# Splitting the per-pair state-times-C product into one GpSimd instruction per state, with the product semaphore, its PE and SP waits and its per-step count rescaled

A Trainium2 kernel in raw Bass, reviewed for correctness before it was run.

## The reference

~~~python
import numpy as np
import jax
import jax.numpy as jnp
def _softmax(x, axis=-1):
    return jax.nn.softmax(x, axis=axis)
def _gelu(x):
    return jax.nn.gelu(x, approximate=True)
def _silu(x):
    return jax.nn.silu(x)
def _sigmoid(x):
    return jax.nn.sigmoid(x)
def _layernorm(x, axis=-1, eps=1e-05):
    m = jnp.mean(x, axis=axis, keepdims=True)
    v = jnp.var(x, axis=axis, keepdims=True)
    return (x - m) / jnp.sqrt(v + eps)
def _scatter_add(tgt, idx, src, axis=0):
    return tgt.at[idx].add(src)
def _segment_sum(src, seg, n):
    return jax.ops.segment_sum(src, seg, n)
kernel_name = 'mk_xattn_seq_d2_seqx_r4_5400b1'
def setup_inputs(seed: int=0):
    np.random.seed(seed)
    _w = jnp.asarray
    def _rec_inputs():
        import jax
        import jax.numpy as jnp
        _rk = jax.random.key(seed)
        x = -0.000929 + 1 * jax.random.normal(jax.random.fold_in(_rk, 1), (16, 512, 256), jnp.float32)
        _lenS = 512 - jax.random.randint(jax.random.fold_in(_rk, 7), (16,), 0, max(1, 512 // 4) + 1, jnp.int32)
        _lenS2 = 64 - jax.random.randint(jax.random.fold_in(_rk, 8), (16,), 0, max(1, 64 // 4) + 1, jnp.int32)
        _ctx_768P = jax.random.normal(jax.random.fold_in(_rk, 11), (16, 16, 192), jnp.float32)
        _ctx_768c = jax.random.dirichlet(jax.random.fold_in(_rk, 511), 0.3 * jnp.ones((16,), jnp.float32), (16, 64))
        _ctx_768t = jnp.einsum('bsk,bkd->bsd', _ctx_768c, _ctx_768P)
        _ctx_768t = _ctx_768t * jax.lax.rsqrt(jnp.mean(jnp.square(_ctx_768t)) + 1e-12) * 0.953939
        ctx_768 = -0.00286756 + 0.998052 * (_ctx_768t + 0.3 * jax.random.normal(jax.random.fold_in(_rk, 611), (16, 64, 192), jnp.float32))
        return (x, ctx_768)
    x, ctx_768 = _rec_inputs()
    def _L0_xattn_setup():
        import jax, jax.numpy as jnp
        import numpy as np
        B_, S_, P_, D_ = (2, 128, 64, 256)
        L_ = 4
        DI_ = 2 * D_
        DS_ = 16
        DC_ = 4
        DR_ = D_ // 16
        PCD_ = 192
        def rmsnorm(x, w, eps=1e-05):
            return x * jax.lax.rsqrt(jnp.mean(x * x, axis=-1, keepdims=True) + eps) * w
        def mamba_block(x, ip_w, cw, cb, xp_w, dtp_w, dtp_b, A_log, Dp, op_w):
            B, S, _ = x.shape
            xz = jnp.einsum('bsd,ed->bse', x, ip_w)
            xi, z = jnp.split(xz, 2, axis=-1)
            xt = xi.transpose(0, 2, 1)
            conv = jax.lax.conv_general_dilated(xt, cw[:, None, :], (1,), [(DC_ - 1, 0)], feature_group_count=DI_) + cb[:, None]
            xi = jax.nn.silu(conv.transpose(0, 2, 1))
            xdbl = jnp.einsum('bse,fe->bsf', xi, xp_w)
            dt, Bm, Cm = jnp.split(xdbl, [DR_, DR_ + DS_], axis=-1)
            dt = jax.nn.softplus(jnp.einsum('bsr,er->bse', dt, dtp_w) + dtp_b)
            A = -jnp.exp(A_log)
            dA = jnp.exp(dt[..., None] * A)
            dBu = dt[..., None] * Bm[:, :, None, :] * xi[..., None]
            def step(h, t):
                da, dbu, c = t
                h = da * h + dbu
                return (h, jnp.einsum('bes,bs->be', h, c))
            h0 = jnp.zeros((B, DI_, DS_), x.dtype)
            _, ys = jax.lax.scan(step, h0, (dA.transpose(1, 0, 2, 3), dBu.transpose(1, 0, 2, 3), Cm.transpose(1, 0, 2)))
            y = ys.transpose(1, 0, 2) + xi * Dp
            y = y * jax.nn.silu(z)
            return jnp.einsum('bse,de->bsd', y, op_w)
        key = jax.random.key(seed)
        ks = jax.random.split(key, 12)
        n = lambda k, s, sc=0.02: jax.random.normal(k, s, dtype=jnp.float32) * sc
        A_log = jnp.log(jnp.broadcast_to(jnp.arange(1, DS_ + 1, dtype=jnp.float32), (L_, DI_, DS_)))
        return {'x': jax.random.normal(ks[0], (B_, S_, D_), dtype=jnp.float32), 'prepend_cond': jax.random.normal(ks[1], (B_, P_, PCD_), dtype=jnp.float32), 'pre_w1': n(ks[2], (PCD_, D_)), 'pre_w2': n(ks[3], (D_, D_)), 'norm_w': jnp.ones((L_, D_), jnp.float32), 'in_proj_w': n(ks[4], (L_, 2 * DI_, D_)), 'conv_w': n(ks[5], (L_, DI_, DC_), 0.1), 'conv_b': jnp.zeros((L_, DI_), jnp.float32), 'x_proj_w': n(ks[6], (L_, DR_ + 2 * DS_, DI_)), 'dt_proj_w': n(ks[7], (L_, DI_, DR_), 0.1), 'dt_proj_b': jax.random.uniform(ks[8], (L_, DI_), jnp.float32, -4.0, -2.0), 'A_log': A_log, 'D_param': jnp.ones((L_, DI_), jnp.float32), 'out_proj_w': n(ks[9], (L_, D_, DI_)), 'final_norm_w': jnp.ones((D_,), jnp.float32)}
    _L0_xattn_all = _L0_xattn_setup()
    _L0_xattn_in = {k: v for k, v in _L0_xattn_all.items() if k in ('pre_w1', 'pre_w2', 'norm_w', 'in_proj_w', 'conv_w', 'conv_b', 'x_proj_w', 'dt_proj_w', 'dt_proj_b', 'A_log', 'D_param', 'out_proj_w', 'final_norm_w')}
    del _L0_xattn_all
    def _L1_xattn_setup():
        import jax, jax.numpy as jnp
        import numpy as np
        DIM1, DIM2, H = (256, 192, 16)
        HID = 4 * DIM1
        EPS = 1e-05
        def layernorm(x, w, b):
            mu = jnp.mean(x, axis=-1, keepdims=True)
            var = jnp.mean((x - mu) ** 2, axis=-1, keepdims=True)
            return (x - mu) * jax.lax.rsqrt(var + EPS) * w + b
        key = jax.random.key(seed)
        ks = jax.random.split(key, 12)
        s1 = 1.0 / np.sqrt(DIM1)
        s2 = 1.0 / np.sqrt(DIM2)
        sh = 1.0 / np.sqrt(HID)
        return {'x': jax.random.normal(ks[0], (4, 256, DIM1), jnp.float32), 'y': jax.random.normal(ks[1], (4, 256, DIM2), jnp.float32), 'ln1_w': jnp.ones((DIM1,), jnp.float32), 'ln1_b': jnp.zeros((DIM1,), jnp.float32), 'ln2_w': jnp.ones((DIM2,), jnp.float32), 'ln2_b': jnp.zeros((DIM2,), jnp.float32), 'ln3_w': jnp.ones((DIM1,), jnp.float32), 'ln3_b': jnp.zeros((DIM1,), jnp.float32), 'Wq': jax.random.uniform(ks[2], (DIM1, DIM1), jnp.float32, -s1, s1), 'Wkv': jax.random.uniform(ks[3], (DIM2, 2 * DIM1), jnp.float32, -s2, s2), 'Wproj': jax.random.uniform(ks[4], (DIM1, DIM1), jnp.float32, -s1, s1), 'bproj': jnp.zeros((DIM1,), jnp.float32), 'W1': jax.random.uniform(ks[5], (DIM1, HID), jnp.float32, -s1, s1), 'b1': jnp.zeros((HID,), jnp.float32), 'W2': jax.random.uniform(ks[6], (HID, DIM1), jnp.float32, -sh, sh), 'b2': jnp.zeros((DIM1,), jnp.float32)}
    _L1_xattn_all = _L1_xattn_setup()
    _L1_xattn_in = {k: v for k, v in _L1_xattn_all.items() if k in ('ln1_w', 'ln1_b', 'ln2_w', 'ln2_b', 'ln3_w', 'ln3_b', 'Wq', 'Wkv', 'Wproj', 'bproj', 'W1', 'b1', 'W2', 'b2')}
    del _L1_xattn_all
    return {'x': x, 'ctx_768': ctx_768, 'L0_xattn_pre_w1': _L0_xattn_in['pre_w1'], 'L0_xattn_pre_w2': _L0_xattn_in['pre_w2'], 'L0_xattn_norm_w': _L0_xattn_in['norm_w'], 'L0_xattn_in_proj_w': _L0_xattn_in['in_proj_w'], 'L0_xattn_conv_w': _L0_xattn_in['conv_w'], 'L0_xattn_conv_b': _L0_xattn_in['conv_b'], 'L0_xattn_x_proj_w': _L0_xattn_in['x_proj_w'], 'L0_xattn_dt_proj_w': _L0_xattn_in['dt_proj_w'], 'L0_xattn_dt_proj_b': _L0_xattn_in['dt_proj_b'], 'L0_xattn_A_log': _L0_xattn_in['A_log'], 'L0_xattn_D_param': _L0_xattn_in['D_param'], 'L0_xattn_out_proj_w': _L0_xattn_in['out_proj_w'], 'L0_xattn_final_norm_w': _L0_xattn_in['final_norm_w'], 'L1_xattn_ln1_w': _L1_xattn_in['ln1_w'], 'L1_xattn_ln1_b': _L1_xattn_in['ln1_b'], 'L1_xattn_ln2_w': _L1_xattn_in['ln2_w'], 'L1_xattn_ln2_b': _L1_xattn_in['ln2_b'], 'L1_xattn_ln3_w': _L1_xattn_in['ln3_w'], 'L1_xattn_ln3_b': _L1_xattn_in['ln3_b'], 'L1_xattn_Wq': _L1_xattn_in['Wq'], 'L1_xattn_Wkv': _L1_xattn_in['Wkv'], 'L1_xattn_Wproj': _L1_xattn_in['Wproj'], 'L1_xattn_bproj': _L1_xattn_in['bproj'], 'L1_xattn_W1': _L1_xattn_in['W1'], 'L1_xattn_b1': _L1_xattn_in['b1'], 'L1_xattn_W2': _L1_xattn_in['W2'], 'L1_xattn_b2': _L1_xattn_in['b2']}
def reference(x, ctx_768, L0_xattn_pre_w1, L0_xattn_pre_w2, L0_xattn_norm_w, L0_xattn_in_proj_w, L0_xattn_conv_w, L0_xattn_conv_b, L0_xattn_x_proj_w, L0_xattn_dt_proj_w, L0_xattn_dt_proj_b, L0_xattn_A_log, L0_xattn_D_param, L0_xattn_out_proj_w, L0_xattn_final_norm_w, L1_xattn_ln1_w, L1_xattn_ln1_b, L1_xattn_ln2_w, L1_xattn_ln2_b, L1_xattn_ln3_w, L1_xattn_ln3_b, L1_xattn_Wq, L1_xattn_Wkv, L1_xattn_Wproj, L1_xattn_bproj, L1_xattn_W1, L1_xattn_b1, L1_xattn_W2, L1_xattn_b2):
    import jax
    import jax.numpy as jnp
    def _L0_xattn_ref(x, prepend_cond, pre_w1, pre_w2, norm_w, in_proj_w, conv_w, conv_b, x_proj_w, dt_proj_w, dt_proj_b, A_log, D_param, out_proj_w, final_norm_w):
        import jax, jax.numpy as jnp
        import numpy as np
        B_, S_, P_, D_ = (2, 128, 64, 256)
        L_ = 4
        DI_ = 2 * D_
        DS_ = 16
        DC_ = 4
        DR_ = D_ // 16
        PCD_ = 192
        def rmsnorm(x, w, eps=1e-05):
            return x * jax.lax.rsqrt(jnp.mean(x * x, axis=-1, keepdims=True) + eps) * w
        def mamba_block(x, ip_w, cw, cb, xp_w, dtp_w, dtp_b, A_log, Dp, op_w):
            B, S, _ = x.shape
            xz = jnp.einsum('bsd,ed->bse', x, ip_w)
            xi, z = jnp.split(xz, 2, axis=-1)
            xt = xi.transpose(0, 2, 1)
            conv = jax.lax.conv_general_dilated(xt, cw[:, None, :], (1,), [(DC_ - 1, 0)], feature_group_count=DI_) + cb[:, None]
            xi = jax.nn.silu(conv.transpose(0, 2, 1))
            xdbl = jnp.einsum('bse,fe->bsf', xi, xp_w)
            dt, Bm, Cm = jnp.split(xdbl, [DR_, DR_ + DS_], axis=-1)
            dt = jax.nn.softplus(jnp.einsum('bsr,er->bse', dt, dtp_w) + dtp_b)
            A = -jnp.exp(A_log)
            dA = jnp.exp(dt[..., None] * A)
            dBu = dt[..., None] * Bm[:, :, None, :] * xi[..., None]
            def step(h, t):
                da, dbu, c = t
                h = da * h + dbu
                return (h, jnp.einsum('bes,bs->be', h, c))
            h0 = jnp.zeros((B, DI_, DS_), x.dtype)
            _, ys = jax.lax.scan(step, h0, (dA.transpose(1, 0, 2, 3), dBu.transpose(1, 0, 2, 3), Cm.transpose(1, 0, 2)))
            y = ys.transpose(1, 0, 2) + xi * Dp
            y = y * jax.nn.silu(z)
            return jnp.einsum('bse,de->bsd', y, op_w)
        p = jax.nn.silu(prepend_cond @ pre_w1) @ pre_w2
        h = jnp.concatenate([p, x], axis=1)
        for l in range(L_):
            h = h + mamba_block(rmsnorm(h, norm_w[l]), in_proj_w[l], conv_w[l], conv_b[l], x_proj_w[l], dt_proj_w[l], dt_proj_b[l], A_log[l], D_param[l], out_proj_w[l])
        h = rmsnorm(h, final_norm_w)
        return h[:, P_:, :]
    def _L1_xattn_ref(x, y, ln1_w, ln1_b, ln2_w, ln2_b, ln3_w, ln3_b, Wq, Wkv, Wproj, bproj, W1, b1, W2, b2):
        import jax, jax.numpy as jnp
        import numpy as np
        DIM1, DIM2, H = (256, 192, 16)
        HID = 4 * DIM1
        EPS = 1e-05
        def layernorm(x, w, b):
            mu = jnp.mean(x, axis=-1, keepdims=True)
            var = jnp.mean((x - mu) ** 2, axis=-1, keepdims=True)
            return (x - mu) * jax.lax.rsqrt(var + EPS) * w + b
        B, N1, C1 = x.shape
        hd = C1 // H
        scale = hd ** (-0.5)
        xn = layernorm(x, ln1_w, ln1_b)
        yn = layernorm(y, ln2_w, ln2_b)
        q = (xn @ Wq).reshape(B, N1, H, hd).transpose(0, 2, 1, 3)
        kv = (yn @ Wkv).reshape(B, y.shape[1], 2, H, hd)
        k = kv[:, :, 0].transpose(0, 2, 1, 3)
        v = kv[:, :, 1].transpose(0, 2, 1, 3)
        attn = jax.nn.softmax(jnp.einsum('bhqd,bhkd->bhqk', q, k) * scale, axis=-1)
        o = jnp.einsum('bhqk,bhkd->bhqd', attn, v).transpose(0, 2, 1, 3).reshape(B, N1, C1)
        x = x + (o @ Wproj + bproj)
        h = jax.nn.gelu(layernorm(x, ln3_w, ln3_b) @ W1 + b1, approximate=False)
        x = x + (h @ W2 + b2)
        return x
    x = _L0_xattn_ref(x, ctx_768, L0_xattn_pre_w1, L0_xattn_pre_w2, L0_xattn_norm_w, L0_xattn_in_proj_w, L0_xattn_conv_w, L0_xattn_conv_b, L0_xattn_x_proj_w, L0_xattn_dt_proj_w, L0_xattn_dt_proj_b, L0_xattn_A_log, L0_xattn_D_param, L0_xattn_out_proj_w, L0_xattn_final_norm_w)
    x = _L1_xattn_ref(x, ctx_768, L1_xattn_ln1_w, L1_xattn_ln1_b, L1_xattn_ln2_w, L1_xattn_ln2_b, L1_xattn_ln3_w, L1_xattn_ln3_b, L1_xattn_Wq, L1_xattn_Wkv, L1_xattn_Wproj, L1_xattn_bproj, L1_xattn_W1, L1_xattn_b1, L1_xattn_W2, L1_xattn_b2)
    return x
_drawn_inputs = setup_inputs
def setup_inputs(seed=0):
    import zlib
    import numpy as np
    out = dict(_drawn_inputs(seed))
    spreads = {'L0_xattn_norm_w': (1.0, 0.6),
     'L0_xattn_conv_b': (0.0, 0.8),
     'L0_xattn_D_param': (1.0, 0.6),
     'L0_xattn_final_norm_w': (1.0, 0.2),
     'L1_xattn_ln1_w': (1.0, 0.6),
     'L1_xattn_ln1_b': (0.0, 2.0),
     'L1_xattn_ln2_w': (1.0, 0.2),
     'L1_xattn_ln2_b': (0.0, 0.278),
     'L1_xattn_ln3_w': (1.0, 0.2),
     'L1_xattn_ln3_b': (0.0, 0.414),
     'L1_xattn_bproj': (0.0, 0.1),
     'L1_xattn_b1': (0.0, 0.1),
     'L1_xattn_b2': (0.0, 0.1)}
    factors = {'L0_xattn_pre_w1': 8.0,
     'L0_xattn_pre_w2': 8.0,
     'L0_xattn_in_proj_w': 5.81,
     'L0_xattn_conv_w': 8.0,
     'L0_xattn_x_proj_w': 8.0,
     'L0_xattn_dt_proj_w': 8.0,
     'L0_xattn_dt_proj_b': 8.0,
     'L0_xattn_A_log': 8.0,
     'L0_xattn_out_proj_w': 5.768}
    for name, (base, spread) in spreads.items():
        noise = np.random.default_rng([zlib.crc32(name.encode()), seed]).standard_normal(out[name].shape)
        drawn = base * np.exp(spread * noise) if base else spread * noise
        out[name] = jnp.asarray(drawn.astype(out[name].dtype))
    for name, factor in factors.items():
        out[name] = (out[name] * factor).astype(out[name].dtype)
    return out
~~~

## The kernel before

This version passed the check below.

Parts that the change does not touch are left out, as marked.

~~~python
import concourse.bass as bass
from concourse import mybir
from contextlib import ExitStack
F32 = mybir.dt.float32
ALU = mybir.AluOpType
ACT = mybir.ActivationFunctionType
AX = mybir.AxisListType
P = 128
B, S, D = 16, 512, 256
LC, DC = 64, 192
L, DI, DS, TAPS, DR = 4, 512, 16, 4, 16
T = 512
KD = D // P
KI = DI // P
SLOTS = 4
BLOCKS = B // SLOTS
HALVES = 2
SEGS = T // LC
G = KI * DS
UNITS = G // 2
CU = DS // 2
Q = 4
QUADS = G // Q
CQ = DS // Q
NB = T // P
RING = 8
SLOTS_H = 12
ZS = 3
XP = 80
B_ROW = 64
HEADS, HD = 16, 16
HID = 4 * D
EPS = 1e-5
NE = KD + KI * TAPS + KI
SAVE = G + KI * (TAPS - 1)
LOG_EXP = "natural_log_exp_and_others"
LOG = "natural_log"
SILU = "silu_and_others"
PRE_BANK = {"dt0": 2, "dt1": 0, "dt2": 2, "dt3": 0, "dxT0": 1, "dxT1": 1, "dxT2": 2, "yt3": 1, "out0": 0, "out1": 2,
            "dxT3": 1, "ms": 1, "xi0": 0, "xi1": 2, "xi2": 1, "xi3": 0, "yt0": 2, "z0": 2, "z1": 1, "z2": 2, "z3": 0,
            "xp": 1, "yt1": 0, "bT": 1, "yt2": 1}
MAIN_BANK = {"xi0": 2, "xi1": 1, "xi2": 2, "xi3": 0, "z0": 1, "z1": 1, "z2": 1, "z3": 2, "dt3": 2, "yt3": 0, "xp": 1,
             "out0": 0, "bT": 1, "yt0": 2, "dt0": 2, "out1": 1, "dxT3": 0, "dt1": 0, "dxT0": 1, "dt2": 0, "ms": 1,
             "dxT1": 2, "yt1": 1, "yt2": 0, "dxT2": 0}
PARTS = {"ms": KD, "xi": KD, "z": KD, "xp": KI, "out": KI}
PRE_PE = {0: [("dxT1", 0)], 2: [("dxT2", 0)], 3: [("yt3", -1)], 4: [("dxT3", 0), ("out0", -1)], 5: [("out1", -1)],
# ... lines 47 to 50 left out
PRE_ACT_FIRST = {2: [("yev3", -1)], 10: [("yev0", 0)], 18: [("yev1", 0)], 26: [("yev2", 0)]}
PRE_ACT = {0: [("ln3", 0)], 1: [("dxT1", 0), ("skip2", 0)], 3: [("dxT2", 0), ("skip3", 0)], 5: [("dxT3", 0)],
# ... lines 53 to 56 left out
PRE_DVE = {1: [("less3", 0), ("ndt3", 0)], 3: [("gate3", -1)], 5: [("res0", -1)], 7: [("res1", -1)],
# ... lines 58 to 63 left out
PRE_POOL = {0: [("dtx2", 0)], 2: [("dtx3", 0)], 28: [("dtx0", 1)], 30: [("dtx1", 1)]}
MAIN_PE = {0: [("xi3", 1)], 2: [("z0", 1)], 4: [("z1", 1)], 5: [("dt3", 0)], 6: [("z2", 1)], 7: [("yt3", -1)],
# ... lines 66 to 71 left out
MAIN_ACT_FIRST = {3: [("yev3", -1)], 11: [("yev0", 0)], 19: [("yev1", 0)], 27: [("yev2", 0)]}
MAIN_ACT = {1: [("xi3", 1)], 3: [("z0", 1)], 5: [("z1", 1)], 6: [("dt3", 0), ("silu_x", 1), ("z2", 1), ("silu_z", 0)],
# ... lines 74 to 77 left out
MAIN_DVE = {1: [("tap12", 1), ("tap20", 1)], 3: [("tap21", 1), ("tap22", 1)], 5: [("tap30", 1), ("tap31", 1), ("tap32", 1)],
# ... lines 79 to 83 left out
MAIN_POOL = {12: [("dtx3", 0)], 18: [("dtx0", 1)], 22: [("dtx1", 1)], 26: [("dtx2", 1)]}
class Phase:
    def __init__(self, steps, slots, before, bk=None):
        self.steps, self.slots, self.before, self.bk = steps, slots, before, bk
        main = bk is not None
        self.bank = MAIN_BANK if main else PRE_BANK
        self.pe_at = MAIN_PE if main else PRE_PE
# ... lines 91 to 93 left out
        for n in range(-2, steps + 1):
            for u in range(UNITS):
                for name, rel in self.pe_at.get(u, []):
                    j = (n + rel, name.split(".")[0])
                    if self.has(n, rel) and j not in self.on_bank:
                        k = self.bank[j[1]]
                        self.on_bank[j] = self.filled[k]
# ... lines 101 to 112 left out
    def main(self):
        return self.bk is not None
PRE_STEPS, MAIN_STEPS = L * HALVES, L * SLOTS
class Count:
    def __init__(self, sem, per, apart=0):
        self.sem, self.per, self.credit = sem, per, 2 * per + apart
# ... lines 119 to 125 left out
def program(nc, xT, ctxT, w_early, ip_x, ip_z, xp_w, dt_w, op_w, a_log, d_par, pre_w1, pre_w2, cst,
            cst_attention, avec, wq, wk, wv, wp, w1, w2, b2, kept, c_rows, out):
    ctx = ExitStack()
    with ctx:
        def sb(name, shape, dt=F32):
            return ctx.enter_context(nc.sbuf_tensor(name, shape, dt))
        def sem(name):
            return ctx.enter_context(nc.semaphore(name))
# ... lines 134 to 142 left out
        ARENA = 47700
        arena = sb("arena", [P, ARENA])
        at = [0]
        def view(*shape):
# ... lines 147 to 156 left out
            return v
        Crep = view(DS, T)
        diagB = view(CQ, NB, P)
        dA = view(RING, T)
        hs = view(SLOTS_H, T)
        xn = view(KD, T)
        xpad = view(2, SEGS * (LC + TAPS - 1))
        xs = view(2, KI, T)
        zs = view(ZS, KI, T)
        xbc = view(2, NB, DS)
        xdbl = view(T)
        u, seen = view(T), view(2, T)
# ... lines 169 to 187 left out
        pw1, pw2 = view(KD, D), view(KD, D)
        assert at[0] <= DS * T
        at[0] = 0
        sq = view(SLOTS, KD, S)
# ... lines 192 to 198 left out
        crs = view(SLOTS * LC)
        cn2 = view(KD, SLOTS, 2 * LC)
        kT = view(KD, SLOTS * LC)
        Kbd = view(SLOTS * KD, 8, LC)
        Vbd = view(SLOTS, 8, 32)
        prob = view(2, 4, 8 * LC)
        mx = view(2, 8)
        den = view(2, 8)
        rden = view(2, 8)
        pT = view(4, S)
        hid = view(2, 8, S)
        otile = view(2, D)
        wq_s, wk_s, wv_s, wp_s = view(KD, D), view(KD, D), view(KD, D), view(KD, D)
        w1_s = view(KD, HID)
        w2_s = view(8, D)
        b2_s = view(D)
        acst = view(424)
        ident, one_row = acst[:, 0:128], acst[0:1, 128:256]
        ones_c = acst[:, 256:384]
        head_mask, v_mask = acst[:, 384:392], acst[:, 392:424]
        ps = ctx.enter_context(nc.psum_tensor("ps", [P, 8, 512], F32))
        input_ps, acc, jobs_ps = ps[:, 0:4, :], ps[:, 4, :], ps[:, 5:8, :]
        cst_loaded, cst_ready = sem("cst_loaded"), sem("cst_ready")
        cst_exp = sem("cst_exp")
        head_loaded, head_done, head_read = sem("head_loaded"), sem("head_done"), sem("head_read")
        h_loaded, ctx_loaded, aw_loaded = sem("h_loaded"), sem("ctx_loaded"), sem("aw_loaded")
        lv_loaded, ipx_loaded, ipz_loaded = sem("lv_loaded"), sem("ipx_loaded"), sem("ipz_loaded")
        xpw_loaded, dtw_loaded, opw_loaded = sem("xpw_loaded"), sem("dtw_loaded"), sem("opw_loaded")
        init_loaded, cinit_loaded, saved = sem("init_loaded"), sem("cinit_loaded"), sem("saved")
        c_stored, c_loaded = sem("c_stored"), [sem(f"c_loaded{k}") for k in range(4)]
        begun, passed = sem("begun"), sem("passed")
        job_done = [sem(f"job_done{k}") for k in range(3)]
        job_read = [sem(f"job_read{k}") for k in range(3)]
        input_ready = Count(sem("input_ready"), QUADS)
        decay = Count(sem("decay_ready"), G)
        state = Count(sem("state_ready"), G)
        kept_state = Count(sem("state_kept"), UNITS)
        prod = Count(sem("product_ready"), UNITS)
        summed = Count(sem("states_summed"), UNITS)
        y_out = Count(sem("y_evicted"), KI)
        normed = Count(sem("norm_scale"), 3)
        xi_out = Count(sem("xi_evicted"), 3 * KI)
        silu_x, silu_z = Count(sem("silu_x_done"), 1), Count(sem("silu_z_done"), 1)
        soft = Count(sem("softplus_parts"), 4 * KI)
        skip = Count(sem("skip_scaled"), KI)
        tapped = Count(sem("taps_done"), 2 * KI, 512)
        maxed = Count(sem("softplus_max"), KI)
        lessened = Count(sem("softplus_less"), KI)
        dtx_ready = Count(sem("dtx_ready"), KI)
        diag_ready = Count(sem("diag_ready"), CQ, 1024)
        counts = [input_ready, decay, state, kept_state, prod, summed, y_out, normed, xi_out, silu_x, silu_z, soft, skip,
                  tapped, maxed, lessened, dtx_ready, diag_ready]
        pre = Phase(PRE_STEPS, HALVES, 0)
        def bank_free(ph, m, name):
            k = ph.bank[name]
            n = ph.on_bank[m, name] + 1
            return n if not ph.main() else ph.bk * ph.filled[k] + (pre.filled[k] + n)
        def await_done(eng, ph, m, name):
            k = ph.bank[name]
            n = ph.on_bank[m, name] + 1
            eng.wait_ge(job_done[k], n if not ph.main() else ph.bk * ph.filled[k] + (pre.filled[k] + n))
        def await_read_of(eng, ph, m, name):
            eng.wait_ge(job_read[ph.bank[name]], bank_free(ph, m, name) + 1)
        def job_bank(ph, name):
            return jobs_ps[:, ph.bank[name], :]
        def read_of(ph, name):
            return job_read[ph.bank[name]]
        jobs = [("ms", b) for b in range(SLOTS)] + [("cmean",)]
        jobs += [("mean", b) for b in range(SLOTS)] + [("cvar",)]
        jobs += [("var", b) for b in range(SLOTS)]
        jobs += [("k", m) for m in range(KD)] + [("v", b) for b in range(SLOTS)]
        jobs += [("q", b, m) for b in range(SLOTS) for m in range(KD)]
        units = [(b, m) for b in range(SLOTS) for m in range(KD)]
        for i, (b, m) in enumerate(units):
            jobs += [("score", b, m, r) for r in range(4)]
# ... lines 274 to 330 left out
                    body(ph, n)
                attend(ph)
        def events(table, ph, n, key):
            return [(n + rel, name) for name, rel in table.get(key, []) if ph.has(n, rel)]
        def place(n, v):
            return (n * UNITS + v) * 2 % SLOTS_H
        def scans(ph, n):
            return 0 <= n < ph.steps
        def ahead(ph, n, v):
            n, v = n + v // UNITS, v % UNITS
            return (n, v) if scans(ph, n) else (None, None)
        block = ctx.enter_context(nc.Block())
        @block.tensor
        def _(pe):
            def make_input(ph, n, w):
                c, quad = w // CQ, w % CQ
                if quad == 0:
                    await_read_of(pe, ph, n, f"dxT{c}")
                if c == 0:
                    pe.wait_ge(diag_ready.sem, diag_ready.at(ph, n, quad + 1))
                pe.wait_ge(state.sem, state.at(ph, n, Q * w))
                for b in range(NB):
                    for r in range(4):
                        rows = slice(32 * r, 32 * r + 32)
                        o = input_ps[:, r, :].rearrange("p (i b s) -> p i b s", b=NB, s=Q)[:, :, b, :]
                        i = nc.tensor.matmul(o, dtxT[rows, c, b, :],
                                             diagB[rows, quad, b, :].rearrange("p (i s) -> p i s", s=Q),
                                             start=True, stop=True)
                i.then_inc(input_ready.sem, 1)
            def sum_pair(ph, n, v):
                c = v // CU
                if v % CU == 0:
                    pe.wait_ge(y_out.sem, y_out.at(ph, n, c))
                    pe.wait_ge(skip.sem, skip.at(ph, n, c + 1))
                    for b in range(NB):
                        nc.tensor.matmul(acc[:, b * P:(b + 1) * P], xs[:, n % 2, c, b * P:(b + 1) * P], eye,
                                         start=b == 0, stop=False, is_transpose=True)
                pe.wait_ge(prod.sem, prod.at(ph, n, v + 1))
                for s in range(2):
                    for b in range(NB):
                        i = nc.tensor.matmul(acc[:, b * P:(b + 1) * P],
                                             hs[:, place(n, v) + s, b * P:(b + 1) * P], eye,
                                             start=False, stop=(v + 1) % CU == 0 and s == 1 and b == NB - 1,
                                             is_transpose=True)
                i.then_inc(summed.sem, 1)
            def job(ph, m, full):
                name, part = full.split(".")[0], full.split(".")[1:]
                parts = range(PARTS.get(name.rstrip("0123"), 1))
                if part:
                    parts = [parts[int(part[0])]]
                o, c, par = job_bank(ph, name), int(name[-1]) if name[-1].isdigit() else 0, m % 2
                if 0 in parts:
                    pe.wait_ge(read_of(ph, name), bank_free(ph, m, name))
                if name == "ms":
                    if 0 in parts:
                        pe.wait_ge(normed.sem, normed.at(ph, m, 1))
                    for k in parts:
                        i = nc.tensor.matmul(o, ones_x, xn[:, k, :], start=k == 0, stop=k == KD - 1)
                elif name[:2] == "xi":
                    if full in ("xi0", "xi0.0"):
                        pe.wait_ge(ipx_loaded, ph.layers(m) * 16)
                        await_read_of(pe, ph, m, "ms")
                    for k in parts:
                        i = nc.tensor.matmul(o, ipx[:, k, c * P:(c + 1) * P], xn[:, k, :], start=k == 0, stop=k == KD - 1)
                elif name[0] == "z":
                    if full in ("z0", "z0.0"):
                        pe.wait_ge(ipz_loaded, ph.layers(m) * 16)
                    for k in parts:
                        i = nc.tensor.matmul(o, ipz[:, k, c * P:(c + 1) * P], xn[:, k, :], start=k == 0, stop=k == KD - 1)
                elif name == "xp":
                    if 0 in parts:
                        pe.wait_ge(xpw_loaded, ph.layers(m) * 16)
                        pe.wait_ge(silu_x.sem, silu_x.at(ph, m, 1))
                    for k in parts:
                        i = nc.tensor.matmul(o[0:XP, :], xpw[:, k, :], xs[:, par, k, :], start=k == 0, stop=k == KI - 1)
                elif name == "bT":
                    await_read_of(pe, ph, m, "xp")
# ... lines 408 to 410 left out
                elif name[:2] == "dt":
                    if c == 0:
                        pe.wait_ge(dtw_loaded, ph.layers(m) * 16)
                        await_read_of(pe, ph, m, "xp")
                    i = nc.tensor.matmul(o, dtw[0:DR + DS + 1, c * P:(c + 1) * P], xdbl[0:DR + DS + 1, :],
                                         start=True, stop=True)
                elif name[:3] == "dxT":
# ... lines 418 to 435 left out
            def body(ph, n):
                for v in range(UNITS):
                    for m, name in events(ph.pe_at, ph, n, v):
                        job(ph, m, name)
                    to, w = ahead(ph, n, v - (3 if ph.main() else 2))
                    if to is not None and (scans(ph, n) or n == ph.steps):
                        sum_pair(ph, to, w)
                    to, w = ahead(ph, n, v + 1)
                    if to is not None and v % 2:
                        make_input(ph, to, w // 2)
            def attention(bk):
# ... lines 447 to 456 left out
                X = [[hT[:, b, k, :] for k in range(KD)] for b in R4]
# ... lines 458 to 560 left out
        def _(act):
            def segments(v):
                return v.rearrange("p (b t) -> p b t", b=SEGS)
            def decay_of(ph, n, g):
                if g % DS == 0:
                    await_read_of(act, ph, n, f"dt{g // DS}")
                act.wait_ge(state.sem, state.at(ph, n, g - RING + 1))
                o, i = dA[:, g % RING, :], dt[:, g // DS, :]
                if not ph.main():
                    o, i = segments(o)[:, :, 1:LC], segments(i)[:, :, 1:LC]
                nc.scalar.activation(o, i, ACT.Exp, scale=rate[:, ph.layer(n), g:g + 1]).then_inc(decay.sem, 1)
            def event(ph, m, name):
                c, par = int(name[-1]) if name[-1].isdigit() else 0, m % 2
                if name[:2] == "ye":
                    act.wait_ge(summed.sem, summed.at(ph, m, (c + 1) * CU))
                    if c > 1:
                        await_done(act, ph, m, f"yt{c - 2}")
# ... lines 578 to 596 left out
                elif name[:2] == "xi":
# ... lines 598 to 602 left out
                    if c == 0:
                        act.wait_ge(lv_loaded, ph.layers(m) * 16)
                        if not ph.main() and m > 1:
                            act.wait_ge(saved, (m - 1) * 16)
                        if ph.main():
# ... lines 608 to 649 left out
                elif name == "bT":
                    act.wait_ge(diag_ready.sem, diag_ready.at(ph, m - 1))
                    await_done(act, ph, m, name)
                    turned = job_bank(ph, name)[:, 0:NB * XP].rearrange("p (b s) -> p b s", b=NB)
                    nc.scalar.activation(xbc[:, par, :, :], turned[:, :, B_ROW:B_ROW + DS], ACT.Copy
                                         ).then_inc(read_of(ph, name), 1)
                elif name[:2] == "dt":
# ... lines 657 to 677 left out
            def body(ph, n):
                for v in range(UNITS):
                    for m, name in events(ph.act_first, ph, n, v):
                        event(ph, m, name)
                    to, w = ahead(ph, n, v + 3)
                    if to is not None:
                        decay_of(ph, to, 2 * w)
                        decay_of(ph, to, 2 * w + 1)
                    for m, name in events(ph.act_at, ph, n, v):
                        event(ph, m, name)
            def begin(ph):
                if not ph.main():
                    for half in range(HALVES):
                        for m in range(KD):
# ... lines 692 to 774 left out
        def _(dve):
            def scan(ph, n, g):
# ... lines 777 to 784 left out
                quad = input_ps.rearrange("p r t -> p (r t)")
                nc.vector.tensor_tensor_scan(hs[:, place(n, v) + g % 2, :], dA[:, g % RING, :], quad[:, g % Q::Q],
                                             init[:, n % 2, g:g + 1] if ph.main() else 0.0, ALU.mult, ALU.add
                                             ).then_inc(state.sem, 1)
            def event(ph, m, name):
                c, par = int(name[-1]) if name[-1].isdigit() else 0, m % 2
                if name[:4] == "norm":
# ... lines 792 to 794 left out
                    i = nc.vector.scalar_tensor_tensor(xn[:, c, :], hT[:, ph.slot(m), c, :], norm_w[:, c:c + 1],
                                                       job_bank(ph, "ms"), ALU.mult, ALU.mult)
                    if c == 1:
                        i.then_inc(read_of(ph, "ms"), 1)
                elif name[:3] == "tap":
# ... lines 800 to 806 left out
                    if k == 2:
                        dve.wait_ge(summed.sem, summed.at(ph, m - 2, c * CU + 1))
                    w = pad[:, k:k + T]
                    if not ph.main():
                        w = pad.rearrange("p (b t) -> p b t", b=SEGS)[:, :, k:k + LC]
                        o, acc_c = (x.rearrange("p (b t) -> p b t", b=SEGS) for x in (o, acc_c))
                    i = nc.vector.scalar_tensor_tensor(o, w, taps[:, c, k:k + 1], acc_c, ALU.mult, ALU.add)
                    i.then_inc(tapped.sem if k < 2 else read_of(ph, f"xi{c}"), 1)
                elif name[0] == "q":
                    dve.wait_ge(soft.sem, soft.at(ph, m, 4 * c + 2))
                    dve.wait_ge(decay.sem, decay.at(ph, m - 1, (c + 1) * DS))
                    nc.vector.scalar_tensor_tensor(dt[:, c, :], job_bank(ph, f"dt{c}"), 0.0, u, ALU.max, ALU.add
                                                   ).then_inc(maxed.sem, 1)
# ... lines 820 to 829 left out
                elif name[:4] == "gate":
                    dve.wait_ge(silu_z.sem, silu_z.at(ph, m, 1))
                    await_done(dve, ph, m, f"yt{c}")
                    nc.vector.tensor_tensor(zs[:, m % ZS, c, :], job_bank(ph, f"yt{c}"), zs[:, m % ZS, c, :], ALU.mult
                                            ).then_inc(read_of(ph, f"yt{c}"), 1)
                else:
# ... lines 836 to 839 left out
            def body(ph, n):
                for v in range(UNITS):
                    for s in range(2):
                        if scans(ph, n):
# ... lines 844 to 856 left out
            def attend(ph):
                bk = ph.bk
                X = [[hT[:, b, k, :] for k in range(KD)] for b in R4]
# ... lines 860 to 864 left out
                for b in R4:
                    v = hT[:, b, :, :]
                    nc.vector.tensor_tensor(sq[:, b, :, :], v, v, ALU.mult).then_inc(av.sem, 1)
                done(f"sq{SLOTS - 1}")
                for b in R4:
                    dve.wait_ge(asc.sem, asc.upto(bk, f"rs{b}"))
                    for k in range(KD):
                        nc.vector.scalar_tensor_tensor(X[b][k], X[b][k], fin_w[:, k:k + 1], rs[:, b, :],
                                                       ALU.mult, ALU.mult).then_inc(av.sem, 1)
                dve.wait_ge(ctx_loaded, bk * 48 + 48)
                await_job(dve, bk, ("cmean",))
# ... lines 876 to 881 left out
                for k in range(KD):
                    nc.vector.tensor_tensor(csq[kp(k), k, :], cc[kp(k), k, :], cc[kp(k), k, :], ALU.mult
                                            ).then_inc(av.sem, 1)
                def centre(job, b, first):
# ... lines 886 to 890 left out
                    await_read(dve, bk, (job, b))
                    nc.vector.tensor_tensor(sq[:, b, :, :], xna[:, b, :, :], xna[:, b, :, :], ALU.mult
                                            ).then_inc(av.sem, 1)
                def scaled(b, w, rname):
                    dve.wait_ge(asc.sem, asc.upto(bk, f"{rname}{b}"))
                    for k in range(KD):
                        nc.vector.scalar_tensor_tensor(xna[:, b, k, :], xna[:, b, k, :], w[:, k:k + 1],
                                                       rs[:, b, :], ALU.mult, ALU.mult).then_inc(av.sem, 1)
                done(f"fin{SLOTS - 1}{KD - 1}")
                for b in R4:
                    centre("mean", b, "cen")
                dve.wait_ge(asc.sem, asc.upto(bk, "crs"))
                for k in range(KD):
                    nc.vector.scalar_tensor_tensor(cc[kp(k), k, :], cc[kp(k), k, :], ln2_w[kp(k), k:k + 1],
                                                   crs[kp(k), :], ALU.mult, ALU.mult).then_inc(av.sem, 1)
                done(f"csq_{SLOTS - 1}")
                for b in R4:
                    scaled(b, ln1_w, "rv")
                for b in R4:
                    j = ("v", b)
                    await_job(dve, bk, j)
                    nc.vector.tensor_tensor(Vbd[:, b, :, :], abank(j)[:, 0:D].rearrange("p (a d) -> p a d", d=32),
                                            v_mask.unsqueeze(1).broadcast_to([P, 8, 32]), ALU.mult
                                            ).then_inc(read_sem(j), 1)
                for b, m in units:
                    await_read(dve, bk, ("k", m))
                    nc.vector.tensor_tensor(Kbd[:, KD * b + m, :, :],
                                            kT[:, m, b * LC:(b + 1) * LC].unsqueeze(1).broadcast_to([P, 8, LC]),
                                            head_mask.unsqueeze(2).broadcast_to([P, 8, LC]), ALU.mult
                                            ).then_inc(av.sem, 1)
                def normaliser(i):
# ... lines 922 to 943 left out
                normaliser(len(tiles) - 1)
                for b in R4:
                    for m in range(KD):
                        j = ("proj", b, m)
                        await_job(dve, bk, j)
                        nc.vector.scalar_tensor_tensor(X[b][m], abank(j), bproj[:, m:m + 1], X[b][m],
                                                       ALU.add, ALU.add).then_inc(read_sem(j), 1)
                for b in R4:
                    centre("mean3", b, "den")
                done(f"dsq{SLOTS - 1}")
                for b in R4:
                    scaled(b, ln3_w, "r3")
                for b in R4:
                    for r in range(4):
                        j = ("down", b, r)
                        dve.wait_ge(stored[r % 2], bk * 128 + (b * 2 + r // 2) * 16 + 16)
                        await_job(dve, bk, j)
                        nc.vector.tensor_copy(otile[:, r % 2, :], abank(j)[:, 0:D]).then_inc(read_sem(j), 1)
            dve.wait_ge(cst_exp, 1)
            for s in counts:
                nc.vector.sem_inc(s.sem, s.credit)
            for s in job_read + aread + [av.sem, asc.sem, apl.sem]:
                nc.vector.sem_inc(s, 1)
            for s in stored:
                nc.vector.sem_inc(s, 16)
            nc.vector.sem_inc(cst_ready, 1)
            walk(dve, begin, body, attend)
        @block.gpsimd
        def _(pool):
            def keep(ph, n, v):
                pool.wait_ge(state.sem, state.at(ph, n, 2 * v + 2))
                if v == 0 and n > 1:
                    pool.wait_ge(saved, (n - 1) * 16)
                a = place(n, v)
                nc.gpsimd.tensor_copy(save[:, n % 2, :].rearrange("p (b g) -> p g b", b=SEGS)[:, 2 * v:2 * v + 2, :],
                                      hs[:, a:a + 2, LC - 1:T:LC]).then_inc(kept_state.sem, 1)
            def product(ph, n, v):
                pair = v % CU
                if v < CU and v % 2 == 0:
                    pool.wait_ge(c_loaded[v // 2], ph.count(1, n, 1) * 16)
                pool.wait_ge(state.sem, state.at(ph, n, 2 * v + 2))
                if not ph.main():
                    pool.wait_ge(kept_state.sem, kept_state.at(ph, n, v + 1))
                a = place(n, v)
                nc.gpsimd.tensor_tensor(hs[:, a:a + 2, :], hs[:, a:a + 2, :], Crep[:, 2 * pair:2 * pair + 2, :], ALU.mult
                                        ).then_inc(prod.sem, 1)
            def diag(ph, m, quad):
                if quad == 0:
                    await_read_of(pool, ph, m, "bT")
                pool.wait_ge(input_ready.sem, input_ready.at(ph, m - 1, QUADS - CQ + quad + 1))
                shape = [P, NB, 32, Q]
                nc.gpsimd.tensor_tensor(diagB[:, quad, :, :].rearrange("p b (i s) -> p b i s", s=Q),
                                        minus32.unsqueeze(1).unsqueeze(3).broadcast_to(shape),
                                        xbc[:, m % 2, :, Q * quad:Q * quad + Q].unsqueeze(2).broadcast_to(shape),
                                        ALU.mult).then_inc(diag_ready.sem, 1)
            def event(ph, m, name):
                c = int(name[-1])
                await_read_of(pool, ph, m, f"dt{c}")
                if c > 0:
                    await_done(pool, ph, m, f"dxT{c - 1}")
                elif m > 0:
                    await_done(pool, ph, m - 1, "dxT3")
                nc.gpsimd.tensor_tensor(dtx, dt[:, c, :], xs[:, m % 2, c, :], ALU.mult).then_inc(dtx_ready.sem, 1)
            def body(ph, n):
                for v in range(UNITS):
                    if scans(ph, n):
                        if not ph.main():
                            keep(ph, n, v)
                        product(ph, n, v)
                    for m, name in events(ph.pool_at, ph, n, v):
                        event(ph, m, name)
                    if v >= UNITS - CU and v % 2 == 0 and ph.has(n, 1):
                        diag(ph, n + 1, (v - (UNITS - CU)) // 2)
            def attend(ph):
                bk = ph.bk
                for i, (b, m, r) in enumerate(tiles):
                    pool.wait_ge(av.sem, av.upto(bk, f"rec{i}"))
                    v = prob[:, m, r, :].rearrange("p (a k) -> p a k", a=8)
                    nc.gpsimd.tensor_tensor(v, v, rden[:, i % 2, :].unsqueeze(2).broadcast_to([P, 8, LC]),
                                            ALU.mult).then_inc(apl.sem, 1)
            pool.wait_ge(cst_ready, 1)
            walk(pool, lambda ph: None, body, attend)
        @block.sync
        def _(sp):
# ... lines 1028 to 1035 left out
            def body(ph, n):
# ... lines 1037 to 1044 left out
                        sp.sem_inc(passed, 1)
                    slot = bass.ds(ph.bk * SLOTS + ph.slot(n + 2), 1)
                    sp.dma_start(cinit[:, n % 2, :], kept[ph.layer(n + 2), slot, :, G:SAVE].rearrange("a p w -> p (a w)")
                                 ).then_inc(cinit_loaded, 16)
                if m < 0:
                    return
                if 0 <= n < ph.steps - 1 and ph.slot(n) == last:
                    await_done(sp, ph, n, "dt3")
                    sp.dma_start(dtw[0:DR + DS + 1, :], dt_w[ph.layer(m)]).then_inc(dtw_loaded, 16)
                if ph.main() and m < ph.steps:
                    sp.wait_ge(state.sem, state.at(ph, n))
                    sp.sem_inc(passed, 1)
                    slot = bass.ds(ph.bk * SLOTS + ph.slot(m), 1)
                    sp.dma_start(init[:, m % 2, :], kept[ph.layer(m), slot, :, 0:G].rearrange("a p w -> p (a w)")
                                 ).then_inc(init_loaded, 16)
                if 1 <= n < ph.steps and ph.slot(n - 1) == last:
                    await_done(sp, ph, n - 1, "out1")
                    sp.dma_start(opw, rows(op_w[ph.layer(n)])).then_inc(opw_loaded, 16)
                if m < ph.steps:
                    if ph.slot(m) == last and m < ph.steps - 1:
                        lay = ph.layer(m) + 1
                        await_read_of(sp, ph, m, "xi3")
                        sp.dma_start(lv, w_early[lay]).then_inc(lv_loaded, 16)
                        sp.dma_start(ipx, rows(ip_x[lay])).then_inc(ipx_loaded, 16)
                        await_done(sp, ph, m, "xp")
                        sp.dma_start(xpw, rows(xp_w[lay])).then_inc(xpw_loaded, 16)
                        await_done(sp, ph, m, "z3")
                        sp.dma_start(ipz, rows(ip_z[lay])).then_inc(ipz_loaded, 16)
                    if ph.main() or m > 1:
                        for k in range(4):
                            sp.wait_ge(c_loaded[k], ph.count(1, m, -1) * 16)
                        sp.sem_inc(passed, 1)
                    await_read_of(sp, ph, m, "xp")
                    sp.dma_start(c_rows[m % 2], xdbl[DR:DR + DS, :]).then_inc(c_stored, 16)
                    sp.wait_ge(c_stored, ph.count(1, m, 1) * 16)
                    sp.sem_inc(passed, 1)
                    for k in range(4):
                        sp.wait_ge(prod.sem, prod.at(ph, n, UNITS - CU + 2 * k + 2))
                        sp.dma_start(Crep[:, 4 * k:4 * k + 4, :], c_rows[m % 2, 4 * k:4 * k + 4, :].partition_broadcast(P)
                                     ).then_inc(c_loaded[k], 16)
                if not ph.main() and scans(ph, n):
                    sp.wait_ge(kept_state.sem, kept_state.at(ph, n, UNITS))
                    half = ph.slot(n) * SEGS
                    sp.dma_start(kept[ph.layer(n), half:half + SEGS, :, :].rearrange("b p w -> p b w"),
                                 save[:, n % 2, :].rearrange("p (b w) -> p b w", b=SEGS)).then_inc(saved, 16)
            def begin(ph):
                if ph.main():
                    await_read_of(sp, pre, PRE_STEPS - 1, "out1")
                    sp.wait_ge(saved, PRE_STEPS * 16)
                    for i in range(2):
                        sp.wait_ge(stored[i], ph.bk * 128 + 16)
                    for b in range(SLOTS):
                        sp.dma_start(hT[:, b, :, :],
                                     xT[bass.ds(ph.bk * SLOTS + b, 1), :, :].rearrange("a (k p) t -> p (a k) t", p=P)
                                     ).then_inc(h_loaded, 16)
                else:
                    for dst, src in [*split_rows(hctx, ctxT), *split_rows(pw1, pre_w1), (pw2, rows(pre_w2))]:
                        sp.dma_start(dst, src).then_inc(head_loaded, 16)
                sp.dma_start(lv, w_early[0]).then_inc(lv_loaded, 16)
                sp.dma_start(ipx, rows(ip_x[0])).then_inc(ipx_loaded, 16)
                sp.dma_start(ipz, rows(ip_z[0])).then_inc(ipz_loaded, 16)
                sp.dma_start(xpw, rows(xp_w[0])).then_inc(xpw_loaded, 16)
                sp.dma_start(dtw[0:DR + DS + 1, :], dt_w[0]).then_inc(dtw_loaded, 16)
                sp.dma_start(opw, rows(op_w[0])).then_inc(opw_loaded, 16)
            def attend(ph):
                bk = ph.bk
                mine = ctxT[:, bass.ds(bk * (SLOTS * LC), SLOTS * LC)]
                await_read_of(sp, ph, MAIN_STEPS - 1, "out1")
                for dst, src in [(acst, cst_attention), *split_rows(ctxs, mine)]:
                    sp.dma_start(dst, src).then_inc(ctx_loaded, 16)
                for dst, src in [*split_rows(wk_s, wk), *split_rows(wv_s, wv)]:
                    sp.dma_start(dst, src).then_inc(aw_loaded, 16)
                for dst, src in ((wq_s, wq), (wp_s, wp), (w1_s, w1), (w2_s, w2)):
                    sp.dma_start(dst, src.rearrange("(k p) m -> p k m", p=P)).then_inc(aw_loaded, 16)
                sp.dma_start(b2_s[0:1, :], b2).then_inc(aw_loaded, 16)
# ... lines 1120 to 1127 left out
def _inputs(x, ctx_768, **w):
# ... lines 1129 to 1142 left out
    cst[:, 256:288] = -1.0 * (p[:, None] % 32 == p[None, :32])
    cst[DR + DS, 288] = 1.0
    cst_attention = np.zeros((P, 424), np.float32)
    cst_attention[:, 0:128] = p[:, None] == p[None, :]
# ... lines 1147 to 1161 left out
    xp_w[:, :, 0:DR] = xp[:, :, 0:DR]
    xp_w[:, :, DR:DR + DS] = xp[:, :, DR + DS:]
    xp_w[:, :, B_ROW:B_ROW + DS] = xp[:, :, DR:DR + DS]
    dt_w = np.zeros((L, DR + DS + 1, DI), np.float32)
    dt_w[:, 0:DR, :] = a(L0 + "dt_proj_w").transpose(0, 2, 1)
    dt_w[:, DR + DS, :] = a(L0 + "dt_proj_b")
    return {
        "xT": f(np.asarray(x).transpose(0, 2, 1)),
# ... lines 1170 to 1174 left out
        "op_w": f(a(L0 + "out_proj_w").transpose(0, 2, 1)),
        "a_log": f(a(L0 + "A_log").reshape(L, KI, P, DS).transpose(2, 0, 1, 3).reshape(P, L, G)),
        "d_par": f(a(L0 + "D_param").reshape(L, KI, P).transpose(2, 0, 1)),
        "pre_w1": f(a(L0 + "pre_w1")), "pre_w2": f(a(L0 + "pre_w2")),
# ... lines 1179 to 1183 left out
def kernel(**inputs):
# ... lines 1185 to 1188 left out
    aps = {k: nc.dram_tensor(k, v.shape, F32, kind="ExternalInput").ap() for k, v in arrays.items()}
    aps["kept"] = nc.dram_tensor("kept", (L, B, P, SAVE), F32, kind="Internal").ap()
    aps["c_rows"] = nc.dram_tensor("c_rows", (2, DS, T), F32, kind="Internal").ap()
    aps["out"] = nc.dram_tensor("out", (B, S, D), F32, kind="ExternalOutput").ap()
# ... lines 1193 to 1196 left out
~~~

## The change

The Mamba scan produces states one at a time, but the GpSimd multiplication by C worked on two states at once and had to wait for both scans. The change issues one multiplication per state, so GpSimd can start on the first state of a pair while VectorE still scans the second. TensorE then starts transposing and summing the first product earlier. The `product_ready` semaphore now counts `G` = 64 per step instead of `UNITS` = 32, and every wait on it is restated in those units.

~~~diff
--- before.py
+++ after.py
@@ -232,9 +232,9 @@
         input_ready = Count(sem("input_ready"), QUADS)
         decay = Count(sem("decay_ready"), G)
         state = Count(sem("state_ready"), G)
         kept_state = Count(sem("state_kept"), UNITS)
-        prod = Count(sem("product_ready"), UNITS)
+        prod = Count(sem("product_ready"), G)
         summed = Count(sem("states_summed"), UNITS)
         y_out = Count(sem("y_evicted"), KI)
         normed = Count(sem("norm_scale"), 3)
         xi_out = Count(sem("xi_evicted"), 3 * KI)
@@ -364,10 +364,10 @@
                     pe.wait_ge(skip.sem, skip.at(ph, n, c + 1))
                     for b in range(NB):
                         nc.tensor.matmul(acc[:, b * P:(b + 1) * P], xs[:, n % 2, c, b * P:(b + 1) * P], eye,
                                          start=b == 0, stop=False, is_transpose=True)
-                pe.wait_ge(prod.sem, prod.at(ph, n, v + 1))
                 for s in range(2):
+                    pe.wait_ge(prod.sem, prod.at(ph, n, 2 * v + s + 1))
                     for b in range(NB):
                         i = nc.tensor.matmul(acc[:, b * P:(b + 1) * P],
                                              hs[:, place(n, v) + s, b * P:(b + 1) * P], eye,
                                              start=False, stop=(v + 1) % CU == 0 and s == 1 and b == NB - 1,
@@ -977,17 +977,16 @@
                 a = place(n, v)
                 nc.gpsimd.tensor_copy(save[:, n % 2, :].rearrange("p (b g) -> p g b", b=SEGS)[:, 2 * v:2 * v + 2, :],
                                       hs[:, a:a + 2, LC - 1:T:LC]).then_inc(kept_state.sem, 1)
             def product(ph, n, v):
-                pair = v % CU
                 if v < CU and v % 2 == 0:
                     pool.wait_ge(c_loaded[v // 2], ph.count(1, n, 1) * 16)
-                pool.wait_ge(state.sem, state.at(ph, n, 2 * v + 2))
-                if not ph.main():
-                    pool.wait_ge(kept_state.sem, kept_state.at(ph, n, v + 1))
-                a = place(n, v)
-                nc.gpsimd.tensor_tensor(hs[:, a:a + 2, :], hs[:, a:a + 2, :], Crep[:, 2 * pair:2 * pair + 2, :], ALU.mult
-                                        ).then_inc(prod.sem, 1)
+                for s in range(2):
+                    g, a = 2 * v + s, place(n, v) + s
+                    pool.wait_ge(state.sem, state.at(ph, n, g + 1))
+                    if not ph.main():
+                        pool.wait_ge(kept_state.sem, kept_state.at(ph, n, v + 1))
+                    nc.gpsimd.tensor_tensor(hs[:, a, :], hs[:, a, :], Crep[:, g % DS, :], ALU.mult).then_inc(prod.sem, 1)
             def diag(ph, m, quad):
                 if quad == 0:
                     await_read_of(pool, ph, m, "bT")
                 pool.wait_ge(input_ready.sem, input_ready.at(ph, m - 1, QUADS - CQ + quad + 1))
@@ -1078,9 +1077,9 @@
                     sp.dma_start(c_rows[m % 2], xdbl[DR:DR + DS, :]).then_inc(c_stored, 16)
                     sp.wait_ge(c_stored, ph.count(1, m, 1) * 16)
                     sp.sem_inc(passed, 1)
                     for k in range(4):
-                        sp.wait_ge(prod.sem, prod.at(ph, n, UNITS - CU + 2 * k + 2))
+                        sp.wait_ge(prod.sem, prod.at(ph, n, G - DS + 4 * k + 4))
                         sp.dma_start(Crep[:, 4 * k:4 * k + 4, :], c_rows[m % 2, 4 * k:4 * k + 4, :].partition_broadcast(P)
                                      ).then_inc(c_loaded[k], 16)
                 if not ph.main() and scans(ph, n):
                     sp.wait_ge(kept_state.sem, kept_state.at(ph, n, UNITS))
~~~

## The check

The check is the build for the chip, then a run in the instruction-level simulator with its race detector on. The run must end, and the outputs must be finite and agree with the reference within bounds. The ways it can end:

A. it passes
B. a data race: two accesses to the same memory (SBUF, PSUM or DRAM) that nothing orders, a PSUM bank conflict among them
C. a semaphore race: a wait that different increments can meet, or an increment or clear that is not ordered with a wait and can change what the wait sees
D. deadlock or hang: instructions wait on each other for ever, whether the build finds the cycle, the simulator stops, or the run times out
E. NaN or inf turns up in an output or on the way
F. wrong values: finite, but they differ from the reference by more than the check allows
G. a read of memory that was never written or still holds another tile's data, or an access out of bounds
H. the build refuses the kernel: no space, an operand or instruction that the hardware rules do not allow, or a check of the builder such as low-precision accumulation
I. the chip stops the program with an error

## The review, before the run

Constants: `DS` = 16, `G` = 64, `UNITS` = 32, `CU` = 8, `SLOTS_H` = 12, 8 pre steps, 16 main steps per block, 4 blocks.

**Product semaphore, counts.** Only `product` increments `prod`, besides the start credit from `nc.vector.sem_inc(s.sem, s.credit)`. It now adds two per unit, which is 64 per step and matches `Count(sem("product_ready"), G)`. The credit becomes 2·64 = 128, the same as `state` and `decay` use. The final value is about 128 + 512 + 4·1024 = 4736, which `state` already reaches. GpSimd starts behind `pool.wait_ge(cst_ready, 1)`, and VectorE raises that after the credits, so no product increment can mix with the credit.

**PE wait.** `prod.at(ph, n, 2 * v + s + 1)` is exactly the count after product g = 2v+s. Unit 0 waits for 1 and 2; unit 31 waits for 63 and 64. The matmuls for `s` read `hs[:, place(n, v) + s, ...]`, the slot that product wrote. `summed` still rises only after the last transpose of s = 1, so it still covers both slots.

**SP wait.** The old target `UNITS - CU + 2k + 2` gives 26, 28, 30, 32. The new `G - DS + 4k + 4` gives 52, 56, 60, 64, exactly double. The last readers of Crep rows 4k..4k+3 are g = 48+4k..51+4k, whose final count is 52+4k, so the Crep overwrite is still ordered. At n = -1 in the pre phase, k = 3 needs 128 − 64 + 64 = 128, which the credit meets.

**hs slots.** `place` is even and at most 10, so `place(n, v) + s` stays within 12 and a pair never wraps. Product s = 0 may now overlap scan 2v+1. That scan writes the other slot and takes its initial value from `init` or 0.0, not from the neighbour. Each product waits for `state.at(ph, n, g + 1)`, its own scan.

**Pre phase.** `keep` reads both slots after `state` 2v+2. Both in-place products wait for `kept_state.at(ph, n, v + 1)`, so neither overwrites values before they are saved. The repeated wait is redundant and harmless.

**Crep index.** `g % DS` equals 2·(v % 8) + s, the same rows as the former `2 * pair` slice. The waits on `c_loaded[v // 2]` at v = 0, 2, 4, 6 come before the first product of each group of four rows.

**acc bank.** The start transposes still wait on `y_out` and `skip`, and the transposes run in the same order with the same start and stop flags. A PE wait between the two states does not touch the accumulation bits.

**Deadlock.** Every PE and GpSimd wait sits where the old one did or later, and needs no more than the old one. Input generation still waits explicitly for `state.at(ph, n, Q * w)`, so it did not lean on the stronger product wait. No new cycle appears.

**GpSimd rules.** The Trainium skill (GPSIMD Engine Reference) warns that consecutive Pool instructions do not order the Q7 cores. The two products touch different slots, and each core works on its own partitions, so nothing is needed between them. Operands are fp32 SBUF tiles of [128, 512].

**Numerics.** The multiplications and the summing order are the same.

**Least trusted place.** Lines outside the excerpt could hold another use of `prod` in old units. VectorE's slot reuse naturally depends on `summed`, and a default-count `prod.at(ph, n)` would rescale by itself. A second, smaller doubt is the build. In the main loop wait values depend on `ph.bk`, and `prod` now shares the 1024-per-block scale with `state`. The `apart` argument suggests that equal values were once a nuisance. On PE, a `state` value 4w asked for at v = 2w−1 recurs as a `prod` value at v = 2w+2. That is three units later, so only a couple of values could be held across.

Chances: A 0.90, B 0.03, C 0.01, D 0.015, E 0.003, F 0.01, G 0.005, H 0.025, I 0.002.

Forecast: A

## The result

The version passed the check. It also gave the right result on a Trainium2 chip.

## Which parts matter

Each of these was run through the same check:

- the change without its part at lines 368 to 370 (from `pe.wait_ge(prod.sem, prod.at(ph, n, v + 1))`) of the kernel before: failed with a data race ("RaceCondition: Single-core race (core 0) / WRITE(arena) without proper synchronization with prior op READ(arena) which is PE instruction #103, but this WRITE is only synchronized with PE instructions through #70. / Prior Instruction I-196 :  PE Matmult wait:S[product_ready]>=130 out=[dt.float32@ps_set+2048:[[4096, 128], [1, 128]]] in=[dt.float32@csts_set:[[289, 128], [1, 128]], dt.float32@arena_set+15360:[[47700, 128], [1, 128]]] start_tensor_calc=False stop_tensor_calc=False is_transpose=True tile_size=(128, 128) tile_position=(0, 0) ")
- the change without its part at lines 981 to 989 (from `pair = v % CU`) of the kernel before: deadlocked ("DeadlockException: Deadlock detected! / simulate(): machine quiescent with 34 timeline(s) still parked — deadlock: /   core 0 I-22336: parked on SemWait { wait: SyncWait { sync_type: semaphore, id: 133, ant_name: Some("state_ready"), wait_mode: sem_ge_imm, wait_value: Some(141), wait_reg: None }, receive_overhead_ns: 8 }")
- the change without its part at lines 1082 to 1082 (from `sp.wait_ge(prod.sem, prod.at(ph, n, UNITS - CU + 2 * k + 2))`) of the kernel before: failed with a data race ("RaceCondition: Single-core race (core 0) / WRITE(arena) without proper synchronization with prior op READ(arena) which is Pool instruction #75, but this WRITE is only synchronized with Pool instructions through #73. The current op is SDMA packets on HWDGE queue of SP (qSPDynamicHW) engines 0,1,2,3,4,5,6,7,8,9,10,11,12,13,14,15 (#27 on engine 0). / Prior Instruction I-45132 :  PL TensorTensor wait:S[state_kept]>=85 out=[dt.float32@arena_set+16384:[[47700, 128], [1, 512]]] in=[dt.float32@arena_set+16384:[[47700, 128], [1, 512]], dt.float32@arena_set+4096:[")

## Why

The change changes the unit of one semaphore. Its producer and its two kinds of consumer must change together, and the three runs with a part left out show what each of those three edits carries. The definition of `Count.at` is left out, but the tool's numbers fit a start credit of 2·`per` (128 for `product_ready` and `state_ready`, 64 for `state_kept`) plus the count within pre step 0.

**PE reads.** Product g is now increment g + 1 of its step. `pe.wait_ge(prod.sem, prod.at(ph, n, 2 * v + s + 1))` therefore waits for exactly the product that rewrote `hs[:, place(n, v) + s, ...]`.

With the old line kept, unit 1 waits for 128 + 2 = 130, which only covers g = 0 and 1. The tool names that read: `wait:S[product_ready]>=130`, on `arena_set+15360`. In the printed view order `hs` starts at 8192 + 2048 + 4096 = 14336, so 15360 is slot 2, unit 1's first state. The message does not name the writer. The in-place product g = 2 is the write to that slot that the halved wait no longer orders.

**GpSimd products.** With `product` left as it was, a step gives 32 increments while PE asks for 64.
- Pre step 0, in PE order: at v = 5, `sum_pair` for unit 3 comes before `make_input(ph, to, w // 2)` for quad 3 (g = 12 to 15).
- Unit 3 first asks for 7 increments. Quads 0 to 2 feed only 12 scans, so the paired code gives 6.
- The seventh pair needs g = 12, whose input PE makes after the wait it is parked on.

So `state` stops at 128 + 12 = 140. The printed waiter wants 141, which fits ScalarE's `state.at(ph, n, g - RING + 1)` at g = 20; no other printed wait on `state` asks for 13 in a step. In the full change unit 3 needs products up to g = 7, which quads 0 and 1 already feed.

**Crep reload.** `prod.at(ph, n, G - DS + 4 * k + 4)` asks for 52, 56, 60 and 64. The last readers of rows 4k to 4k+3 are g = 48 + 4k to 51 + 4k, so the last is increment 52 + 4k.

With the old line, k = 2 asks for 30. The tool shows a product with `S[state_kept]>=85`, that is 64 + 21, so v = 20. It works on `arena_set+16384`, which is slot 4, so g = 40, and reads `arena_set+4096`, Crep row 8. That row belongs to k = 2, and product 40 lies beyond the 30 that the old wait covers.

**In-place products.** Each waits for its own scan through `state.at(ph, n, g + 1)`. In the pre phase both also wait for `kept_state.at(ph, n, v + 1)`, so the last column of each segment is copied before it is multiplied. Dropping that wait was not run. Because `keep` waits for both scans of the pair, GpSimd can start the first product before the second scan is done only in the main phase; the split PE wait lets TensorE start on the first product before the second is done in both phases.

**Not settled.** VectorE's wait before reusing an `hs` slot is left out above; the pass shows no fault there but not the line. No run isolates the semaphore's new `per`, and no timing is shown.

## On a chip

The version also gave the right result on a Trainium2 chip, so that question is answered for the run reported. The GPSIMD Engine Reference page of the Trainium skill says consecutive Pool instructions do not order the Q7 cores, but in the pre phase the code waits on `state_kept` between the copy and the products, and the two products of a pair write different `hs` slots, with each core on its own partitions. Whether the split is faster is shown by nothing above: it doubles the number of GpSimd product instructions.

## The review in hindsight

The forecast of A was right. The deciding steps were counts: PE's `2 * v + s + 1` set against the slot it reads, and SP's 52, 56, 60, 64 set against the last reader of each group of Crep rows. The runs with those lines left out failed with races on an `hs` slot that PE reads and on a `Crep` row that SP reloads.

The deadlock paragraph rested on the remark that each new wait "needs no more than the old one". For the printed PE and GpSimd waits that is a sound argument and needs no trace of the loop; the SP wait rests on its exactly doubled count. It did not mention that PE runs `sum_pair` ahead of `make_input` in one unit, which is where PE stops at v = 5 in the run with too few increments.

The place named as least trusted, other uses of `prod` in lines left out, was a fair doubt that the pass closed for the run made. One small thing was passed over: in the pre phase a product gains no overlap with its pair's second scan, because `keep` still waits for both scans.

## What to carry to other kernels

When one instruction is split into several that each increment a semaphore, restate every wait on it in the new unit and match each to the last access it protects. A wait left in the old unit asks for too little and can race; a producer left in the old unit gives too little and can hang. For the hang, read the waiting engine in code order: a wait that stands before the work which feeds its own producer closes a cycle as soon as it asks for more increments than the work fed so far can yield.
